# A change to a kernel

A Trainium2 kernel in raw Bass. Each change is traced through the code before it is run; then its result is given, and at the end why.

## The inputs

From the reference program:

~~~python
kernel_name = 'mk_xattn_seq_d2_seqx_r4_f3f353'
~~~

The reference program's inputs, by name, type and shape:

~~~text
x: float32 [8, 100, 512]
ctx_2048: float32 [8, 361, 512]
L0_xattn_w_q: float32 [512, 512]
L0_xattn_w_k: float32 [512, 512]
L0_xattn_w_v: float32 [512, 512]
L0_xattn_w_o: float32 [512, 512]
L0_xattn_alpha: float32 []
L1_xattn_ln1_scale: float32 [512]
L1_xattn_ln1_offset: float32 [512]
L1_xattn_wq1: float32 [512, 2048]
L1_xattn_bq1: float32 [2048]
L1_xattn_wk1: float32 [512, 2048]
L1_xattn_bk1: float32 [2048]
L1_xattn_wv1: float32 [512, 2048]
L1_xattn_bv1: float32 [2048]
L1_xattn_wo1: float32 [2048, 512]
L1_xattn_bo1: float32 [512]
L1_xattn_bias_k1: float32 [1, 1, 16, 128]
L1_xattn_bias_v1: float32 [1, 1, 16, 128]
L1_xattn_ln2_scale: float32 [512]
L1_xattn_ln2_offset: float32 [512]
L1_xattn_wq2: float32 [512, 2048]
L1_xattn_bq2: float32 [2048]
L1_xattn_wk2: float32 [512, 2048]
L1_xattn_bk2: float32 [2048]
L1_xattn_wv2: float32 [512, 2048]
L1_xattn_bv2: float32 [2048]
L1_xattn_wo2: float32 [2048, 512]
L1_xattn_bo2: float32 [512]
L1_xattn_bias_k2: float32 [1, 1, 16, 128]
L1_xattn_bias_v2: float32 [1, 1, 16, 128]
L1_xattn_ln_mlp_scale: float32 [512]
L1_xattn_ln_mlp_offset: float32 [512]
L1_xattn_w_fc1: float32 [512, 2048]
L1_xattn_b_fc1: float32 [2048]
L1_xattn_w_fc2: float32 [2048, 512]
L1_xattn_b_fc2: float32 [512]
~~~

## The kernel

This version passes the check below. Parts that the changes do not touch are left out, as marked.

~~~python
from contextlib import ExitStack
import numpy as np
import concourse.bass as bass
from concourse import mybir
F32 = mybir.dt.float32
F32R = mybir.dt.float32r
ACT = mybir.ActivationFunctionType
ALU = mybir.AluOpType
AX_X = mybir.AxisListType.X
P = 128
B, L, D = 8, 100, 512
S = 361
T = S + 1
H = 16
DC = D // P
HALVES = 2
TURNS = HALVES
NB = B // HALVES
N = NB * L
NQ = N // 2
CH = 121
CHUNKS = [(0, CH), (CH, CH), (2 * CH, T - 2 * CH)]
LAYERS = 2
FB = 16
EPS = 1e-5
HEAD_SCALE = float(P) ** -0.5
FULL_SCALE = float(D) ** -0.5
BQ, BK, BV, BIAS_K = range(4)
SCALE_COL, OFFSET_COL, RES_COL = range(3)
BLK = 125
SLOTS = 5
RING = SLOTS * L
BLOCKS = [(j * BLK, min(BLK, H * L - j * BLK)) for j in range(-(-H * L // BLK))]
UNITS = [(0, 1), (2, 3), (4, 5), (6, 7), (8, 9), (10, 11, 12)]
WIDE = 350
PT_STEP = BLK + 1
STEPS = [(k, b) for k in range(len(UNITS)) for b in range(NB)]
LATE = (2, 4)
ASIDE = (7, 12, 15)
PIECES = {
# ... lines 41 to 53 left out
PLACES = ["start"] + [(k, b, place) for k, b in STEPS for place in "amb"] + ["last turn", "last attend", "end"]
KINDS = "qkvo"
def pieces(place):
    return [(word[0], int(word[1:])) for word in PIECES.get(place, "").split()]
ORDER = [piece for place in PLACES for piece in pieces(place)]
W_AT = {piece: i for i, piece in enumerate(ORDER)}
OUTPUTS = {"q": 1, "k": DC, "v": 1, "o": DC}
R_AT = {piece: sum(OUTPUTS[kind] for kind, _ in ORDER[:i]) for i, piece in enumerate(ORDER)}
R_LAYER = sum(OUTPUTS[kind] for kind, _ in ORDER)
W_LAYER = len(ORDER)
WBUFS = 4
KEYS = 4
CTX_COLUMNS_AT = (5, 7, 9, 11)
CTX_ROWS_AT = (6, 8, 10, 12)
MEAN_AFTER, CENTRED_AFTER, SQUARED_AFTER, SQUARES_AFTER = 0, (1, 2), (2, 3), 3
ROOTS_AFTER, INVERTED_AFTER, SCALED_AFTER = 4, (6, 8), (10, 12)
STAGES = 2
TURNED = [(k, b, x) for k, b in STEPS for x in range(len(UNITS[k]))]
SCORED = sorted(TURNED, key=lambda at: (at[0], *((at[2], at[1]) if at[0] in LATE and at[1] < 2 else (2, at[1])), at[2]))
T_AT = {at: i for i, at in enumerate(TURNED)}
S_AT = {at: i for i, at in enumerate(SCORED)}
S_LAYER = len(S_AT)
PARTS = [2 if len(unit) == 2 else DC for unit in UNITS]
U_AT = {(k, b): sum(PARTS[kk] for kk, _ in STEPS[:i]) for i, (k, b) in enumerate(STEPS)}
U_LAYER = sum(PARTS[k] for k, _ in STEPS)
def made_in_order():
    def products(place):
        return [("y", R_AT[piece] + m) for piece in pieces(place) for m in range(OUTPUTS[piece[0]])]
    def attended(k, b):
        return [("u", U_AT[k, b] + part) for part in range(PARTS[k])]
    order, before = products("start"), []
    for k, b in STEPS:
        order += products((k, b, "a")) + products((k, b, "m")) + before + products((k, b, "b"))
        before = attended(k, b)
    return order + products("last turn") + products("last attend") + before + products("end")
MADE = made_in_order()
M_AT = {made: i for i, made in enumerate(MADE)}
MBUFS = 5
UNIT_OF = [next(k for k, unit in enumerate(UNITS) if sum(BLOCKS[unit[-1]]) >= (h + 1) * L) for h in range(H)]
def build(nc, xT_d, ctxT_d, ctx_d, l0w_d, alpha_d, head_w_d, cols_d, rows_d, norm_d, mlp_w_d, mlp_b_d, out_d):
    s0_d = nc.dram_tensor("s0_scratch", (H * N,), F32).ap()
    diff_d = nc.dram_tensor("diff_scratch", (LAYERS * H, P), F32).ap()
    dv_d = nc.dram_tensor("dv_scratch", (2, LAYERS * H * P), F32).ap()
    with ExitStack() as ctx:
        def sb(name, shape, dt=F32, stack=ctx):
            return stack.enter_context(nc.sbuf_tensor(name, shape, dt))
        def split(name, shape, stack=ctx):
            return sb(name + "_hi", shape, F32R, stack), sb(name + "_lo", shape, F32R, stack)
        def sem(name):
            return ctx.enter_context(nc.semaphore(name))
# ... lines 104 to 120 left out
        r_hi = sb("ctx_rows_hi", [P, NB * 3, D], F32R)
# ... lines 122 to 132 left out
        with ExitStack() as single:
# ... lines 134 to 136 left out
            with ExitStack() as batches:
                x1 = sb("x1", [P, DC, N], F32, batches)
                x1_hi, x1_lo = split("x1", [P, DC, N], batches)
                p0_hi, p0_lo = split("p0", [P, 2, 3, L], batches)
                u_rows = sb("u_rows", [P, 2, D], F32, batches)
                prob0 = sb("prob0", [P, 2, T], F32, batches)
                w0 = sb("w0", [P, DC, LAYERS * H], F32, batches)
            sb("l0w_space", [P, 4 * DC * D], F32, single)
            qk_hi, qk_lo = split("w_qk", [P, DC, D], single)
            vo_hi, vo_lo = split("w_vo", [P, DC, D], single)
# ... lines 147 to 171 left out
        aside_hi, aside_lo = split("aside", [P, N])
        with ExitStack() as before_layers:
            key_stage = sb("key_stage", [P, KEYS, D], F32, before_layers)
        w_hi, w_lo = zip(*[split(f"wbuf{j}", [P, D]) for j in range(WBUFS)])
        stage = [sb(f"stage{j}", [P, D]) for j in range(STAGES)]
        psum = ctx.enter_context(nc.psum_tensor("psum", [P, 8, 512], F32))
        bank = [psum[:, j, :] for j in range(8)]
        S_BANK, PT_BANK, M_BANK = 0, 2, 3
        def sems(names):
            return [sem(n) for n in names.split()]
        const_ready, const0, rows_clear = sems("const_ready const0 rows_clear")
        alpha_ld, cols_ld, mlp_b_ld = sems("alpha_ld cols_ld mlp_b_ld")
        x_ld = [sem(f"x_ld{j}") for j in range(2)]
# ... lines 185 to 187 left out
        l0w_ld = [sem(f"l0w_ld{j}") for j in range(2 * DC)]
        x_hi_s, x_lo_s, ct_hi_s, ct_lo_s, cr_hi_s, cr_lo_s = sems("x_hi_s x_lo_s ct_hi_s ct_lo_s cr_hi_s cr_lo_s")
        lw_mm, lw_hi, lw_lo, lq_mm, lq_hi, lq_lo, lr_mm, lr_hi, lr_done = sems(
            "lw_mm lw_hi lw_lo lq_mm lq_hi lq_lo lr_mm lr_hi lr_done")
        ls_mm, ls_max, ls_neg, ls_exp, ls_rcp, ls_norm = sems("ls_mm ls_max ls_neg ls_exp ls_rcp ls_norm")
        lp_mm, lp_hi, lp_lo, lu_mm, lu_copied, lt_mm, lu_hi, lu_lo = sems("lp_mm lp_hi lp_lo lu_mm lu_copied lt_mm lu_hi lu_lo")
        rows_ld, diff_s, diff_out, kw_s, kw_sum, w0_hi_s, w0_s, kdot_s, kdot_done, b0_mm, b0_s = sems(
            "rows_ld diff_s diff_out kw_s kw_sum w0_hi_s w0_s kdot_s kdot_done b0_mm b0_s")
# ... lines 196 to 210 left out
        def wait(eng, s, count):
            if count > 0:
                eng.wait_ge(s, count)
        def chunk(ap, c):
            return ap[:, c * P:(c + 1) * P]
        def attended(turn):
            return ((h_hi, h_lo), (x1_hi, x1_lo))[turn]
        def piece(n):
            return slice(n * NQ, (n + 1) * NQ)
        def batch(b):
            return slice(b * L, (b + 1) * L)
        def slot(h):
            return slice(h % SLOTS * L, (h % SLOTS + 1) * L)
        def columns(ap):
            return ap.rearrange("p (b q) -> p b q", q=L)
        def made_queries(h):
            if h in ASIDE:
                return columns(aside_hi[:, :]), columns(aside_lo[:, :])
            return a_hi[:, DC - 1, :, slot(h)], a_lo[:, DC - 1, :, slot(h)]
        def ring(f, rows):
            return slice(f % RING, f % RING + rows)
        def ring_parts(k):
            f0, f1 = BLOCKS[UNITS[k][0]][0], sum(BLOCKS[UNITS[k][-1]])
            turn = min(f1, (f0 // RING + 1) * RING)
            return [(0, turn - f0, ring(f0, turn - f0))] + [(turn - f0, f1 - f0, ring(turn, f1 - turn))] * (f1 > turn)
        def pt_columns(k, x):
            f0, rows = BLOCKS[UNITS[k][x]]
            start = f0 - BLOCKS[UNITS[k][0]][0]
            return slice(start, start + rows)
        def later_out(j, turn, m):
            n = (0, DC, 2 * DC)[j + turn] + m
            return n, bank[1 + n % 3][:, 0:N]
        def norm_at(half, l):
            return half * (LAYERS + 1) + l
        BETWEEN = norm_at(1, 0)
        def mean_of(j, n):
            return bank[5 + n if j == BETWEEN else n][:, 0:NQ]
        def var_of(j, n):
            return bank[5 + n][:, NQ:N] if j == BETWEEN else bank[2 + n][:, 0:NQ]
        def made_bank(kind, n):
            return bank[M_BANK + (M_AT[kind, n] + 2) % MBUFS]
        def n_pieces(j, n):
            return j * 2 + n + 1
        def n_chunks(j, n, c):
            return (j * 2 + n) * DC + c + 1
        def mlp_out(m):
            return bank[(2, 3, 4, 7)[m]][:, 0:N]
        block = ctx.enter_context(nc.Block())
        @block.sync
        def _(sp):
            def load_ctx_columns(use, b):
                sp.dma_start(c_in[:, :, b * T:(b + 1) * T], ctxT_d[use % TURNS * NB + b]).then_inc(ct_ld[b], 16)
            def load_ctx_rows(use, b):
                rows = ctx_d[use % TURNS * NB + b].rearrange("(t p) d -> p t d", p=CH)
                sp.dma_start(r_in[0:CH, 3 * b:3 * b + 3, :], rows).then_inc(cr_ld[b], 16)
            def load_stage(use, src):
                sp.dma_start(stage[use % STAGES][:, :], src).then_inc(stage_ld[use % STAGES], 16)
            def load_key_weights(i):
                wait(sp, kw_s, i - KEYS + 1)
                sp.dma_start(kb[:, i % KEYS, :], diff_d[i].partition_broadcast(P)).then_inc(kb_ld[i % KEYS], 16)
                sp.dma_start(key_stage[:, i % KEYS, :], head_w_d[i * 4 + KINDS.index("q")]).then_inc(kb_ld[i % KEYS], 16)
            sp.dma_start(xT[:, :, :], xT_d[0]).then_inc(x_ld[0], 16)
            load_ctx_columns(0, 0)
            load_ctx_rows(0, 0)
            sp.dma_start(rows_both[:, :, :, :], rows_d).then_inc(rows_ld, 16)
            sp.dma_start(cols[:, :, :], cols_d).then_inc(cols_ld, 16)
            sp.dma_start(norm_p[:, :, :, :], norm_d.rearrange("l p c k -> p l c k")).then_inc(norm_ld, 16)
            for b in range(1, NB):
                load_ctx_columns(0, b)
                load_ctx_rows(0, b)
            sp.wait_ge(diff_s, 1)
            sp.dma_start(diff_d, diff[:, 0, :]).then_inc(diff_out, 16)
            sp.wait_ge(dv_lo_s, 1)
            sp.dma_start(dv_d[0].rearrange("(h k) -> h k", k=P), dv_hi[:, :].bitcast(F32)).then_inc(dv_out, 16)
            sp.dma_start(dv_d[1].rearrange("(h k) -> h k", k=P), dv_lo[:, :].bitcast(F32)).then_inc(dv_out, 16)
            sp.wait_ge(diff_out, 16)
            for i in range(4):
                load_key_weights(i)
            sp.wait_ge(lw_mm, 8)
            sp.dma_start(x1[:, :, :], xT_d[1]).then_inc(x_ld[1], 16)
            sp.dma_start(alpha_col[:, :], alpha_d.partition_broadcast(P)).then_inc(alpha_ld, 16)
            sp.dma_start(mlp_b[:, :], mlp_b_d).then_inc(mlp_b_ld, 16)
            for i in range(4, 8):
                load_key_weights(i)
            for b in range(NB):
                sp.wait_ge(ls_mm, b + 1)
                load_ctx_columns(1, b)
                sp.wait_ge(lu_mm, b + 1)
                load_ctx_rows(1, b)
                load_key_weights(8 + 2 * b)
                load_key_weights(9 + 2 * b)
            for i in range(16, 25):
                load_key_weights(i)
            sp.wait_ge(lr_done, 2 * DC)
            sp.dma_start(out_d[1], xT[:, :, :]).then_inc(landed, 16)
            for i in range(25, LAYERS * H):
                load_key_weights(i)
            def load_weights(ph, i):
                kind, h = ORDER[i]
                wait(sp, stage_free, ph * W_LAYER + i - STAGES + 1)
                load_stage(ph * W_LAYER + i, head_w_d[((ph % LAYERS) * H + h) * 4 + KINDS.index(kind)])
# ... lines 312 to 369 left out
        def _(pool):
            def copy(out, in_):
                return nc.gpsimd.tensor_tensor(out, in_, zero_col[0:in_.shape[0], :].broadcast_to(tuple(in_.shape)), ALU.add)
# ... lines 373 to 377 left out
            def ctx_rows_lo(use, b):
                at = slice(3 * b, 3 * b + 3)
                pool.wait_ge(cr_hi_s, use * NB + b + 1)
                nc.gpsimd.tensor_tensor(r_lo[0:CH, at, :], r_in[0:CH, at, :], r_hi[0:CH, at, :].bitcast(F32),
                                        ALU.subtract).then_inc(cr_lo_s, 1)
            def key_diff():
                pool.wait_ge(rows_ld, 16)
                nc.gpsimd.tensor_tensor(diff[:, :, :], rows_both[:, :, 1, :], rows_both[:, :, 0, :], ALU.subtract)\
                  .then_inc(diff_s, 1)
                pool.wait_ge(diff_s, 1)
                copy(dv_hi[:, :], diff[:, 1, :]).then_inc(dv_hi_s, 1)
                pool.wait_ge(dv_hi_s, 1)
                nc.gpsimd.tensor_tensor(dv_lo[:, :], diff[:, 1, :], dv_hi[:, :].bitcast(F32), ALU.subtract)\
                  .then_inc(dv_lo_s, 1)
                pool.wait_ge(cols_ld, 16)
                nc.gpsimd.tensor_tensor(k_dot[:, :], cols[:, BIAS_K, :], cols[:, BK, :], ALU.subtract).then_inc(kdot_s, 1)
                pool.wait_ge(kdot_s, 1)
                nc.gpsimd.tensor_tensor(k_dot[:, :], k_dot[:, :], cols[:, BQ, :], ALU.mult).then_inc(kdot_done, 1)
            def key_weights(i):
                pool.wait_ge(kb_ld[i % KEYS], i // KEYS * 32 + 32)
                wait(pool, kw_sum, i - 1)
                nc.gpsimd.tensor_tensor(kw[:, i % 2, :, :], key_stage[:, i % KEYS, :].rearrange("p (c k) -> p c k", k=P),
                                        kb[:, i % KEYS, :].unsqueeze(1).broadcast_to((P, DC, P)), ALU.mult).then_inc(kw_s, 1)
            def split_weights(ph, i):
# ... lines 402 to 408 left out
                elif ph > 0:
                    user = ORDER[W_LAYER - WBUFS + i]
                    pool.wait_ge(y_mm, (ph - 1) * R_LAYER + R_AT[user] + OUTPUTS[user[0]])
                copy(hi, held).then_inc(w_hi_s, 1)
                pool.wait_ge(w_hi_s, ph * W_LAYER + i + 1)
                nc.gpsimd.tensor_tensor(lo, held, hi.bitcast(F32), ALU.subtract).then_inc(stage_free, 1)
            keys = iter(range(LAYERS * H))
            def some_key_weights(count):
                for _ in range(count):
                    key_weights(next(keys))
            key_diff()
            ctx_rows_lo(0, 0)
            ctx_rows_lo(0, 1)
            ctx_rows_lo(0, 2)
            some_key_weights(2)
            ctx_rows_lo(0, 3)
            some_key_weights(6)
            ctx_rows_lo(1, 0)
            some_key_weights(4)
            ctx_rows_lo(1, 1)
            some_key_weights(3)
            ctx_rows_lo(1, 2)
            some_key_weights(3)
            ctx_rows_lo(1, 3)
            some_key_weights(LAYERS * H - 18)
            for half in range(HALVES):
                for l in range(LAYERS):
                    ph = half * LAYERS + l
                    for i in range(W_LAYER):
                        if ph == 0 and i == WBUFS - 1:
                            pool.wait_ge(w0_s, LAYERS)
                            pool.wait_ge(dv_out, 32)
                            pool.wait_ge(lr_mm, 3 * DC)
                            nc.gpsimd.memset(dv3[:, :, :].bitcast(F32), 0.0).then_inc(rows_clear, 1)
                            nc.gpsimd.memset(pb3[:, :, :].bitcast(F32), 0.0).then_inc(rows_clear, 1)
                        split_weights(ph, i)
                pool.wait_ge(y_mm, ph * R_LAYER + R_AT["v", H - 1] + 1)
                def w1_low(k):
                    pool.wait_ge(w1_hi_s, half * FB + k + 1)
                    nc.gpsimd.tensor_tensor(w1_lo[:, k % 2, :], mlp_stage[k % 4][:, 0, :],
                                            w1_hi[:, k % 2, :].bitcast(F32), ALU.subtract).then_inc(w1_ready, 1)
# ... lines 450 to 465 left out
        def _(pe):
            def mm3(out, a_h, a_l, x_hi, x_lo, start=True, stop=True):
                pe.matmul(out, a_h, x_hi, start=start, stop=False)
                pe.matmul(out, a_h, x_lo, start=False, stop=False)
                return pe.matmul(out, a_l, x_hi, start=False, stop=stop)
            def product(out, a_h, a_l, x_hi, x_lo, before=lambda c: None):
                for c in range(DC):
                    before(c)
                    mm = mm3(out, a_h(c), a_l(c), x_hi(c), x_lo(c), start=(c == 0), stop=(c == DC - 1))
                return mm
            def key_bias():
                pe.wait_ge(kdot_done, 1)
                pe.wait_ge(lu_copied, TURNS * NB)
                for l in range(LAYERS):
                    mm = pe.matmul(bank[7][0:H, l:l + 1], k_dot[:, l * H:(l + 1) * H], mean_w[:, 0:1])
                mm.then_inc(b0_mm, 1)
            def single_head():
                for j in range(2):
                    for c in range(DC):
                        pe.wait_ge(l0w_ld[j * DC + c], 32)
                        for g in range(DC):
                            mm = pe.matmul(bank[j * DC + g], chunk(l0w[2 * j][:, c, :], g), l0w[2 * j + 1][:, c, :],
                                           start=(c == 0), stop=(c == DC - 1))
                            if c == DC - 1:
                                mm.then_inc(lw_mm, 1)
                def queries0():
                    pe.wait_ge(x_lo_s, 1)
                    pe.wait_ge(lw_lo, DC)
                    for m in range(DC):
                        product(bank[m][:, 0:N], lambda c: chunk(qk_hi[:, c, :], m), lambda c: chunk(qk_lo[:, c, :], m),
                                lambda c: h_hi[:, c, :], lambda c: h_lo[:, c, :]).then_inc(lq_mm, 1)
# ... lines 497 to 509 left out
                def scores0(g):
                    turn, b = divmod(g, NB)
                    pe.wait_ge(ct_lo_s, g + 1)
                    if turn == 1:
                        pe.wait_ge(lr_done, DC)
                    wait(pe, ls_exp, g - 1)
                    ctx_b = slice(b * T, (b + 1) * T)
                    product(bank[4 + g % 2][0:L, 0:T], lambda c: q2_hi[:, c, batch(b)], lambda c: q2_lo[:, c, batch(b)],
                            lambda c: c_hi[:, c, ctx_b], lambda c: c_lo[:, c, ctx_b]).then_inc(ls_mm, 1)
                def turn_probs0(g):
                    pe.wait_ge(ls_norm, g + 1)
                    wait(pe, lp_lo, g)
                    for t, (t0, rows) in enumerate(CHUNKS):
                        mm = pe.transpose(bank[6][0:rows, t * L:(t + 1) * L], prob0[0:L, g % 2, t0:t0 + rows], ident[0:L, 0:L])
                    mm.then_inc(lp_mm, 1)
                def attend0(g):
                    b = g % NB
                    pe.wait_ge(lp_lo, g + 1)
                    pe.wait_ge(cr_lo_s, g + 1)
                    wait(pe, lu_copied, g)
                    for t, (_, rows) in enumerate(CHUNKS):
                        mm = mm3(bank[7][0:L, :], p0_hi[0:rows, g % 2, t, :], p0_lo[0:rows, g % 2, t, :],
                                 r_hi[0:rows, 3 * b + t, :], r_lo[0:rows, 3 * b + t, :], start=(t == 0), stop=(t == 2))
                    mm.then_inc(lu_mm, 1)
                def turned(g):
                    pe.wait_ge(lu_copied, g + 1)
                    wait(pe, lu_lo, g)
                    for m in range(DC):
                        mm = pe.transpose(bank[0][:, m * L:(m + 1) * L], chunk(u_rows[0:L, g % 2, :], m), ident[0:L, 0:L])
                    mm.then_inc(lt_mm, 1)
                queries0()
                pe.wait_ge(lw_lo, 8)
                pe.wait_ge(lq_lo, DC)
                pe.wait_ge(const_ready, 3)
                scores0(0)
                scores0(1)
                for g in range(TURNS * NB):
                    turn, b = divmod(g, NB)
                    turn_probs0(g)
                    if b < 2:
# ... lines 550 to 584 left out
            def normed(j, n):
                return dict(x_hi=lambda c: h_hi[:, c, piece(n)], x_lo=lambda c: h_lo[:, c, piece(n)],
                            before=lambda c: pe.wait_ge(n_lo, n_chunks(j, n, c)))
# ... lines 588 to 605 left out
                def output(kind, h, m=0):
                    return free_bank("y", R_AT[kind, h] + m)[:, 0:N]
# ... lines 608 to 656 left out
                def run_pieces(place, start=0):
                    for kind, h in pieces(place)[start:]:
                        {"q": queries, "k": through_keys, "v": values, "o": project}[kind](h)
# ... lines 660 to 787 left out
        def _(act):
            def copy(out, in_):
                return nc.scalar.activation(out, in_, ACT.Copy)
            def ctx_columns_hi(use, b):
                ctx_b = slice(b * T, (b + 1) * T)
                act.wait_ge(ct_ld[b], use * 16 + 16)
                copy(c_hi[:, :, ctx_b], c_in[:, :, ctx_b]).then_inc(ct_hi_s, 1)
            def ctx_rows_hi(use, b):
                at = slice(3 * b, 3 * b + 3)
                act.wait_ge(cr_ld[b], use * 16 + 16)
                copy(r_hi[0:CH, at, :], r_in[0:CH, at, :]).then_inc(cr_hi_s, 1)
            def single_head():
                for j in range(2):
                    for c in range(DC):
                        act.dma_start(l0w[2 * j][:, c, :], l0w_d[2 * j, :, c, :]).then_inc(l0w_ld[j * DC + c], 16)
                        act.dma_start(l0w[2 * j + 1][:, c, :], l0w_d[2 * j + 1, :, c, :]).then_inc(l0w_ld[j * DC + c], 16)
                def weights_hi(j):
                    for g in range(j * DC, j * DC + DC):
                        act.wait_ge(lw_mm, g + 1)
                        copy((qk_hi, vo_hi)[j][:, g % DC, :], bank[g]).then_inc(lw_hi, 1)
                def queries0_hi(m):
                    act.wait_ge(lq_mm, m + 1)
                    copy(q2_hi[:, m, :], bank[m][:, 0:N]).then_inc(lq_hi, 1)
                def queries1_hi(m):
                    n, out = later_out(0, 0, m)
                    act.wait_ge(lr_mm, n + 1)
                    copy(q2_hi[:, m, :], out).then_inc(lr_hi, 1)
                def exp0(g):
                    act.wait_ge(ls_neg, g + 1)
                    wait(act, lp_mm, g - 1)
                    st = stats[0:L, g % 2, :]
                    nc.scalar.activation(prob0[0:L, g % 2, 1:T], bank[4 + g % 2][0:L, 1:T], ACT.Exp, bias=st[:, 1:2],
                                         scale=FULL_SCALE, accum_out=st[:, 2:3]).then_inc(ls_exp, 1)
                def probs0_hi(g):
                    act.wait_ge(lp_mm, g + 1)
                    wait(act, lu_mm, g - 1)
                    copy(p0_hi[0:CH, g % 2, :, :].rearrange("p t q -> p (t q)"), bank[6][0:CH, 0:3 * L]).then_inc(lp_hi, 1)
                def rows_of(g):
                    act.wait_ge(lu_mm, g + 1)
                    wait(act, lt_mm, g - 1)
                    copy(u_rows[0:L, g % 2, :], bank[7][0:L, :]).then_inc(lu_copied, 1)
                def turned_hi(g):
                    act.wait_ge(lt_mm, g + 1)
                    copy(attended(g // NB)[0][:, :, batch(g % NB)], bank[0][:, 0:DC * L].rearrange("p (m q) -> p m q", q=L))\
                        .then_inc(lu_hi, 1)
                act.wait_ge(x_ld[0], 16)
                copy(h_hi[:, :, :], xT[:, :, :]).then_inc(x_hi_s, 1)
                ctx_columns_hi(0, 0)
                ctx_rows_hi(0, 0)
                ctx_columns_hi(0, 1)
                weights_hi(0)
                ctx_rows_hi(0, 1)
                ctx_columns_hi(0, 2)
                weights_hi(1)
                queries0_hi(0)
                ctx_rows_hi(0, 2)
                queries0_hi(1)
                ctx_columns_hi(0, 3)
                queries0_hi(2)
                queries0_hi(3)
                ctx_rows_hi(0, 3)
                exp0(0)
                exp0(1)
                for g in range(TURNS * NB):
                    turn, b = divmod(g, NB)
                    probs0_hi(g)
                    if g == 0:
                        act.wait_ge(x_ld[1], 16)
                        copy(x1_hi[:, :, :], x1[:, :, :]).then_inc(x_hi_s, 1)
                    if b < 2:
                        exp0(g + 2)
                    elif turn == 0:
                        queries1_hi(b - 2)
                    if b > 0:
                        turned_hi(g - 1)
                    rows_of(g)
                    if g == 2:
                        ctx_columns_hi(1, 0)
                        ctx_rows_hi(1, 0)
                    if g == 3:
                        queries1_hi(2)
                        turned_hi(g)
                        ctx_columns_hi(1, 1)
                        queries1_hi(3)
                        ctx_rows_hi(1, 1)
                        exp0(4)
                        ctx_columns_hi(1, 2)
                        exp0(5)
                        ctx_columns_hi(1, 3)
                        ctx_rows_hi(1, 2)
                    if g == 4:
                        ctx_rows_hi(1, 3)
                turned_hi(7)
            def load_table(function):
                at = (ACT.Exp, ACT.Gelu, ACT.Sqrt).index(function)
                nc.scalar.activation(unused[:, at:at + 1], eps_col[:, :], function)
            def norm_squares(j, n):
                for c in range(DC):
                    act.wait_ge(n_cen, n_chunks(j, n, c))
                    nc.scalar.activation(sq[:, n, c, :], cen[:, n, c, :], ACT.Square).then_inc(n_sq, 1)
            def norm_roots(j):
                for n in range(2):
                    act.wait_ge(n_var, n_pieces(j, n))
                    nc.scalar.activation(var_of(j, n), var_of(j, n), ACT.Sqrt, bias=eps_col[:, :]).then_inc(n_sd, 1)
# ... lines 892 to 920 left out
                def bias_of(kind, h):
                    return cols[:, kind, l * H + h:l * H + h + 1]
                def queries_hi(h):
                    nc.scalar.activation(made_queries(h)[0], made("q", h), ACT.Identity, bias=bias_of(BQ, h))\
                        .then_inc(y_hi, 1)
# ... lines 926 to 929 left out
                def values_hi(h):
                    nc.scalar.activation(a_hi[:, 0, :, slot(h)], made("v", h), ACT.Identity, bias=bias_of(BV, h))\
                        .then_inc(y_hi, 1)
# ... lines 933 to 1073 left out
        def _(dve):
            sub = ALU.subtract
            def low(out, value, hi):
                return nc.vector.tensor_tensor(out, value, hi.bitcast(F32), sub)
            def low_biased(out, value, bias, hi):
                return nc.vector.scalar_tensor_tensor(out=out, in0=value, scalar=bias, in1=hi.bitcast(F32), op0=ALU.add,
                                                      op1=sub)
            def low_scaled(out, value, scale, hi):
                return nc.vector.scalar_tensor_tensor(out=out, in0=value, scalar=scale, in1=hi.bitcast(F32), op0=ALU.mult,
                                                      op1=sub)
            def ctx_columns_lo(use, b):
                dve.wait_ge(ct_hi_s, use * NB + b + 1)
                ctx_b = slice(b * T, (b + 1) * T)
                low(c_lo[:, :, ctx_b], c_in[:, :, ctx_b], c_hi[:, :, ctx_b]).then_inc(ct_lo_s, 1)
            def key_sums(i):
                dve.wait_ge(kw_s, i + 1)
                nc.vector.tensor_reduce(w0[:, :, i], kw[:, i % 2, :, :], AX_X, ALU.add).then_inc(kw_sum, 1)
            def key_parts():
                dve.wait_ge(kw_sum, LAYERS * H)
                nc.vector.tensor_copy(w0_hi[:, :, :], w0[:, :, :]).then_inc(w0_hi_s, 1)
                dve.wait_ge(w0_hi_s, 1)
                low(w0_lo[:, :, :], w0[:, :, :], w0_hi[:, :, :]).then_inc(w0_s, LAYERS)
            def single_head():
                def weights_lo(j):
                    for g in range(j * DC, j * DC + DC):
                        dve.wait_ge(lw_hi, g + 1)
                        low((qk_lo, vo_lo)[j][:, g % DC, :], bank[g], (qk_hi, vo_hi)[j][:, g % DC, :]).then_inc(lw_lo, 1)
                def queries0_lo(m):
                    dve.wait_ge(lq_hi, m + 1)
                    low(q2_lo[:, m, :], bank[m][:, 0:N], q2_hi[:, m, :]).then_inc(lq_lo, 1)
                def queries1_lo(m):
                    n, out = later_out(0, 0, m)
                    dve.wait_ge(lr_hi, n + 1)
                    low(q2_lo[:, m, :], out, q2_hi[:, m, :]).then_inc(lr_done, 1)
                def maxima0(g):
                    st = stats[0:L, g % 2, :]
                    dve.wait_ge(ls_mm, g + 1)
                    nc.vector.reduce_max(st[:, 0:1], bank[4 + g % 2][0:L, 1:T], AX_X).then_inc(ls_max, 1)
                    dve.wait_ge(ls_max, g + 1)
                    nc.vector.tensor_scalar(st[:, 1:2], st[:, 0:1], -FULL_SCALE, None, ALU.mult).then_inc(ls_neg, 1)
                def normalise0(g):
                    st = stats[0:L, g % 2, :]
                    p = prob0[0:L, g % 2, 1:T]
                    dve.wait_ge(ls_exp, g + 1)
                    nc.vector.reciprocal(st[:, 3:4], st[:, 2:3]).then_inc(ls_rcp, 1)
                    dve.wait_ge(ls_rcp, g + 1)
                    nc.vector.tensor_scalar(p, p, st[:, 3:4], None, ALU.mult).then_inc(ls_norm, 1)
                def probs0_lo(g):
                    dve.wait_ge(lp_hi, g + 1)
                    low(p0_lo[0:CH, g % 2, :, :].rearrange("p t q -> p (t q)"), bank[6][0:CH, 0:3 * L],
                        p0_hi[0:CH, g % 2, :, :].rearrange("p t q -> p (t q)")).then_inc(lp_lo, 1)
                def turned_lo(g):
                    u_hi, u_lo = attended(g // NB)
                    dve.wait_ge(lu_hi, g + 1)
                    low(u_lo[:, :, batch(g % NB)], bank[0][:, 0:DC * L].rearrange("p (m q) -> p m q", q=L),
                        u_hi[:, :, batch(g % NB)]).then_inc(lu_lo, 1)
                def residual(turn, m):
                    n, out = later_out(1, turn, m)
                    dve.wait_ge(lr_mm, n + 1)
                    nc.vector.scalar_tensor_tensor(out=xT[:, m, :], in0=out, scalar=alpha_col[:, 0:1],
                                                   in1=(xT, x1)[turn][:, m, :], op0=ALU.mult, op1=ALU.add)\
                        .then_inc(lr_done, 1)
                keys = iter(range(LAYERS * H))
                def some_key_sums(count):
                    for _ in range(count):
                        key_sums(next(keys))
                dve.wait_ge(x_hi_s, 1)
                low(h_lo[:, :, :], xT[:, :, :], h_hi[:, :, :]).then_inc(x_lo_s, 1)
                ctx_columns_lo(0, 0)
                ctx_columns_lo(0, 1)
                weights_lo(0)
                ctx_columns_lo(0, 2)
                weights_lo(1)
                queries0_lo(0)
                queries0_lo(1)
                ctx_columns_lo(0, 3)
                queries0_lo(2)
                queries0_lo(3)
                dve.wait_ge(lw_mm, 8)
                nc.vector.memset(prob0[:, :, 0:1], 0.0)
                maxima0(0)
                normalise0(0)
                maxima0(1)
                for g in range(TURNS * NB):
                    turn, b = divmod(g, NB)
                    if b < 2:
                        normalise0(g + 1)
                    probs0_lo(g)
                    if g == 0:
                        dve.wait_ge(x_hi_s, 2)
                        low(x1_lo[:, :, :], x1[:, :, :], x1_hi[:, :, :]).then_inc(x_lo_s, 1)
                    if b < 2:
                        maxima0(g + 2)
                        if b == 1:
# ... lines 1168 to 1171 left out
                        residual(0, b)
                    if b > 0:
                        turned_lo(g - 1)
                    if g < 3:
                        some_key_sums((2, 3, 3)[g])
                    if g == 2:
                        ctx_columns_lo(1, 0)
                    if g == 3:
                        queries1_lo(2)
                        turned_lo(g)
                        ctx_columns_lo(1, 1)
                        queries1_lo(3)
                        dve.wait_ge(alpha_ld, 16)
                        some_key_sums(3)
                        residual(0, 0)
                        maxima0(4)
                        normalise0(4)
                        residual(0, 1)
                        ctx_columns_lo(1, 2)
                        maxima0(5)
                        ctx_columns_lo(1, 3)
                        some_key_sums(2)
                    if 3 < g < 7:
                        some_key_sums(4)
                turned_lo(7)
                dve.wait_ge(landed, 16)
                for m in range(DC):
                    some_key_sums((2, 2, 2, 1)[m])
                    residual(1, m)
                key_parts()
            def norm_centre(j, x, n):
                dve.wait_ge(n_mean, n_pieces(j, n))
                for c in range(DC):
                    nc.vector.tensor_tensor(cen[:, n, c, :], x[:, c, piece(n)], mean_of(j, n), sub).then_inc(n_cen, 1)
            def norm_invert(j, n):
                dve.wait_ge(n_sd, n_pieces(j, n))
                nc.vector.reciprocal(var_of(j, n), var_of(j, n)).then_inc(n_rstd, 1)
# ... lines 1209 to 1236 left out
                def made(kind, h, m=0):
                    n = R_AT[kind, h] + m
                    return columns(made_bank("y", n)[:, 0:N])
                def hi_made(kind, h, m=0):
                    at = W_AT[kind, h]
                    dve.wait_ge(y_hi, ph * (R_LAYER - H * DC) + sum(OUTPUTS[x] for x, _ in ORDER[:at] if x != "o") + m + 1)
                def bias_of(kind, h):
                    return cols[:, kind, l * H + h:l * H + h + 1]
# ... lines 1245 to 1264 left out
                def run_pieces(place):
                    for kind, h in pieces(place):
                        {"q": queries_lo, "k": through_keys_lo, "v": values_lo, "o": add_output}[kind](h)
# ... lines 1268 to 1367 left out
                def gate_lo(fb):
                    dve.wait_ge(g_hi_s, half * FB + fb + 1)
                    low(g_lo[:, fb % 2, :], gelu[:, fb % 2, :], g_hi[:, fb % 2, :]).then_inc(g_lo_s, 1)
# ... lines 1371 to 1402 left out
def kernel(**inputs):
# ... lines 1404 to 1407 left out
    def rows(m):
        return np.moveaxis(m.reshape(m.shape[:-2] + (m.shape[-2] // P, P, m.shape[-1])), -3, -2)
    def head_cols(m):
        return rows(np.moveaxis(m.reshape(D, H, P), 1, 0)).reshape(H, P, D)
    def both(name):
        return np.stack([a[f"L1_xattn_{name}1"], a[f"L1_xattn_{name}2"]])
    def layer_w(i):
        w = {n: a[f"L1_xattn_{n}{i}"] for n in ("wq", "wk", "wv", "wo")}
        return np.stack([head_cols(w["wq"]), w["wk"].T.reshape(H, P, D), head_cols(w["wv"]), w["wo"].reshape(H, P, D)], 1)
    def norm_cols(*names):
        return np.stack([a[f"L1_xattn_{n}"].reshape(DC, P).T for n in names], 2)
# ... lines 1419 to 1440 left out
    for name, arr in arrays.items():
        feed[f"{name}_dram"] = np.ascontiguousarray(arr)
        args.append(nc.dram_tensor(f"{name}_dram", arr.shape, _mybir.dt.from_np(arr.dtype), kind="ExternalInput").ap())
    out = nc.dram_tensor("out_dram", (HALVES, P, DC, N), F32, kind="ExternalOutput").ap()
# ... lines 1445 to 1448 left out
~~~

## The check

Each version is built for the chip and then run in the instruction-level simulator with its race detector on. The run must end, and the outputs must be finite and agree with the reference within bounds. A version can fail by a data race, a semaphore race, a deadlock, NaN or inf, wrong values, a read of memory that it has not written, or a refusal by the build. The simulator fills memory that was never written with NaN and refuses most reads of bytes that still belong to an earlier tile.

## Change 1, to the kernel above

~~~diff
--- before.py
+++ after.py
@@ -139,8 +139,6 @@
                 x1_hi, x1_lo = split("x1", [P, DC, N], batches)
                 p0_hi, p0_lo = split("p0", [P, 2, 3, L], batches)
                 u_rows = sb("u_rows", [P, 2, D], F32, batches)
-                prob0 = sb("prob0", [P, 2, T], F32, batches)
-                w0 = sb("w0", [P, DC, LAYERS * H], F32, batches)
             sb("l0w_space", [P, 4 * DC * D], F32, single)
             qk_hi, qk_lo = split("w_qk", [P, DC, D], single)
             vo_hi, vo_lo = split("w_vo", [P, DC, D], single)
@@ -172,6 +170,9 @@
         aside_hi, aside_lo = split("aside", [P, N])
         with ExitStack() as before_layers:
             key_stage = sb("key_stage", [P, KEYS, D], F32, before_layers)
+            prob0 = sb("prob0", [P, 2, T], F32, before_layers)
+            sb("before_w0", [P, 2 * D - 2 * T], F32, before_layers)
+            w0 = sb("w0", [P, DC, LAYERS * H], F32, before_layers)
         w_hi, w_lo = zip(*[split(f"wbuf{j}", [P, D]) for j in range(WBUFS)])
         stage = [sb(f"stage{j}", [P, D]) for j in range(STAGES)]
         psum = ctx.enter_context(nc.psum_tensor("psum", [P, 8, 512], F32))
@@ -269,42 +270,60 @@
                 wait(sp, kw_s, i - KEYS + 1)
                 sp.dma_start(kb[:, i % KEYS, :], diff_d[i].partition_broadcast(P)).then_inc(kb_ld[i % KEYS], 16)
                 sp.dma_start(key_stage[:, i % KEYS, :], head_w_d[i * 4 + KINDS.index("q")]).then_inc(kb_ld[i % KEYS], 16)
+            sp.wait_ge(l0w_ld[0], 32)
             sp.dma_start(xT[:, :, :], xT_d[0]).then_inc(x_ld[0], 16)
-            load_ctx_columns(0, 0)
-            load_ctx_rows(0, 0)
             sp.dma_start(rows_both[:, :, :, :], rows_d).then_inc(rows_ld, 16)
             sp.dma_start(cols[:, :, :], cols_d).then_inc(cols_ld, 16)
             sp.dma_start(norm_p[:, :, :, :], norm_d.rearrange("l p c k -> p l c k")).then_inc(norm_ld, 16)
-            for b in range(1, NB):
-                load_ctx_columns(0, b)
-                load_ctx_rows(0, b)
+            sp.wait_ge(l0w_ld[DC - 1], 32)
+            load_ctx_columns(0, 0)
             sp.wait_ge(diff_s, 1)
             sp.dma_start(diff_d, diff[:, 0, :]).then_inc(diff_out, 16)
+            load_ctx_rows(0, 0)
+            load_ctx_columns(0, 1)
+            sp.wait_ge(diff_out, 16)
+            for i in range(4):
+                load_key_weights(i)
+            load_ctx_rows(0, 1)
+            load_ctx_columns(0, 2)
+            load_ctx_rows(0, 2)
+            load_ctx_columns(0, 3)
+            load_ctx_rows(0, 3)
             sp.wait_ge(dv_lo_s, 1)
             sp.dma_start(dv_d[0].rearrange("(h k) -> h k", k=P), dv_hi[:, :].bitcast(F32)).then_inc(dv_out, 16)
             sp.dma_start(dv_d[1].rearrange("(h k) -> h k", k=P), dv_lo[:, :].bitcast(F32)).then_inc(dv_out, 16)
-            sp.wait_ge(diff_out, 16)
-            for i in range(4):
+            for i in range(4, 8):
                 load_key_weights(i)
+            for b in range(2):
+                sp.wait_ge(ls_mm, b + 1)
+                load_ctx_columns(1, b)
             sp.wait_ge(lw_mm, 8)
             sp.dma_start(x1[:, :, :], xT_d[1]).then_inc(x_ld[1], 16)
             sp.dma_start(alpha_col[:, :], alpha_d.partition_broadcast(P)).then_inc(alpha_ld, 16)
             sp.dma_start(mlp_b[:, :], mlp_b_d).then_inc(mlp_b_ld, 16)
-            for i in range(4, 8):
-                load_key_weights(i)
-            for b in range(NB):
-                sp.wait_ge(ls_mm, b + 1)
-                load_ctx_columns(1, b)
-                sp.wait_ge(lu_mm, b + 1)
-                load_ctx_rows(1, b)
-                load_key_weights(8 + 2 * b)
-                load_key_weights(9 + 2 * b)
-            for i in range(16, 25):
-                load_key_weights(i)
+            keys = iter(range(8, LAYERS * H))
+            def some_key_weights(count):
+                for _ in range(count):
+                    load_key_weights(next(keys))
+            sp.wait_ge(ls_mm, 3)
+            load_ctx_columns(1, 2)
+            sp.wait_ge(lu_mm, 1)
+            load_ctx_rows(1, 0)
+            some_key_weights(2)
+            sp.wait_ge(ls_mm, 4)
+            load_ctx_columns(1, 3)
+            sp.wait_ge(lu_mm, 2)
+            load_ctx_rows(1, 1)
+            some_key_weights(3)
+            sp.wait_ge(lu_mm, 3)
+            load_ctx_rows(1, 2)
+            some_key_weights(3)
+            sp.wait_ge(lu_mm, 4)
+            load_ctx_rows(1, 3)
+            some_key_weights(12)
             sp.wait_ge(lr_done, 2 * DC)
             sp.dma_start(out_d[1], xT[:, :, :]).then_inc(landed, 16)
-            for i in range(25, LAYERS * H):
-                load_key_weights(i)
+            some_key_weights(4)
             def load_weights(ph, i):
                 kind, h = ORDER[i]
                 wait(sp, stage_free, ph * W_LAYER + i - STAGES + 1)
@@ -417,24 +436,29 @@
                 for _ in range(count):
                     key_weights(next(keys))
             key_diff()
+            some_key_weights(2)
             ctx_rows_lo(0, 0)
+            some_key_weights(2)
             ctx_rows_lo(0, 1)
+            some_key_weights(2)
             ctx_rows_lo(0, 2)
             some_key_weights(2)
             ctx_rows_lo(0, 3)
-            some_key_weights(6)
+            some_key_weights(4)
             ctx_rows_lo(1, 0)
             some_key_weights(4)
             ctx_rows_lo(1, 1)
-            some_key_weights(3)
+            some_key_weights(4)
             ctx_rows_lo(1, 2)
             some_key_weights(3)
             ctx_rows_lo(1, 3)
-            some_key_weights(LAYERS * H - 18)
+            some_key_weights(LAYERS * H - 23)
             for half in range(HALVES):
                 for l in range(LAYERS):
                     ph = half * LAYERS + l
                     for i in range(W_LAYER):
+                        if ph == 0 and i == WBUFS - 2:
+                            pool.wait_ge(lp_mm, TURNS * NB)
                         if ph == 0 and i == WBUFS - 1:
                             pool.wait_ge(w0_s, LAYERS)
                             pool.wait_ge(dv_out, 32)
@@ -480,14 +504,18 @@
                     mm = pe.matmul(bank[7][0:H, l:l + 1], k_dot[:, l * H:(l + 1) * H], mean_w[:, 0:1])
                 mm.then_inc(b0_mm, 1)
             def single_head():
-                for j in range(2):
+                for c in range(DC):
+                    pe.wait_ge(l0w_ld[c], 32)
+                    for g in range(DC):
+                        mm = pe.matmul(bank[g], chunk(l0w[0][:, c, :], g), l0w[1][:, c, :], start=(c == 0), stop=(c == DC - 1))
+                        if c == DC - 1:
+                            mm.then_inc(lw_mm, 1)
+                def value_weights(g):
                     for c in range(DC):
-                        pe.wait_ge(l0w_ld[j * DC + c], 32)
-                        for g in range(DC):
-                            mm = pe.matmul(bank[j * DC + g], chunk(l0w[2 * j][:, c, :], g), l0w[2 * j + 1][:, c, :],
-                                           start=(c == 0), stop=(c == DC - 1))
-                            if c == DC - 1:
-                                mm.then_inc(lw_mm, 1)
+                        pe.wait_ge(l0w_ld[DC + c], 32)
+                        mm = pe.matmul(bank[DC + g], chunk(l0w[2][:, c, :], g), l0w[3][:, c, :], start=(c == 0),
+                                       stop=(c == DC - 1))
+                    mm.then_inc(lw_mm, 1)
                 def queries0():
                     pe.wait_ge(x_lo_s, 1)
                     pe.wait_ge(lw_lo, DC)
@@ -513,11 +541,15 @@
                     if turn == 1:
                         pe.wait_ge(lr_done, DC)
                     wait(pe, ls_exp, g - 1)
+                    if g < 2:
+                        pe.wait_ge(lw_lo, DC + g + 1)
                     ctx_b = slice(b * T, (b + 1) * T)
                     product(bank[4 + g % 2][0:L, 0:T], lambda c: q2_hi[:, c, batch(b)], lambda c: q2_lo[:, c, batch(b)],
                             lambda c: c_hi[:, c, ctx_b], lambda c: c_lo[:, c, ctx_b]).then_inc(ls_mm, 1)
                 def turn_probs0(g):
                     pe.wait_ge(ls_norm, g + 1)
+                    if g == 0:
+                        pe.wait_ge(lw_lo, DC + 3)
                     wait(pe, lp_lo, g)
                     for t, (t0, rows) in enumerate(CHUNKS):
                         mm = pe.transpose(bank[6][0:rows, t * L:(t + 1) * L], prob0[0:L, g % 2, t0:t0 + rows], ident[0:L, 0:L])
@@ -526,6 +558,8 @@
                     b = g % NB
                     pe.wait_ge(lp_lo, g + 1)
                     pe.wait_ge(cr_lo_s, g + 1)
+                    if g == 0:
+                        pe.wait_ge(lw_lo, 2 * DC)
                     wait(pe, lu_copied, g)
                     for t, (_, rows) in enumerate(CHUNKS):
                         mm = mm3(bank[7][0:L, :], p0_hi[0:rows, g % 2, t, :], p0_lo[0:rows, g % 2, t, :],
@@ -537,12 +571,15 @@
                     for m in range(DC):
                         mm = pe.transpose(bank[0][:, m * L:(m + 1) * L], chunk(u_rows[0:L, g % 2, :], m), ident[0:L, 0:L])
                     mm.then_inc(lt_mm, 1)
+                value_weights(0)
                 queries0()
-                pe.wait_ge(lw_lo, 8)
+                value_weights(1)
                 pe.wait_ge(lq_lo, DC)
                 pe.wait_ge(const_ready, 3)
                 scores0(0)
                 scores0(1)
+                value_weights(2)
+                value_weights(3)
                 for g in range(TURNS * NB):
                     turn, b = divmod(g, NB)
                     turn_probs0(g)
@@ -801,10 +838,9 @@
                     for c in range(DC):
                         act.dma_start(l0w[2 * j][:, c, :], l0w_d[2 * j, :, c, :]).then_inc(l0w_ld[j * DC + c], 16)
                         act.dma_start(l0w[2 * j + 1][:, c, :], l0w_d[2 * j + 1, :, c, :]).then_inc(l0w_ld[j * DC + c], 16)
-                def weights_hi(j):
-                    for g in range(j * DC, j * DC + DC):
-                        act.wait_ge(lw_mm, g + 1)
-                        copy((qk_hi, vo_hi)[j][:, g % DC, :], bank[g]).then_inc(lw_hi, 1)
+                def weights_hi(j, g):
+                    act.wait_ge(lw_mm, j * DC + g + 1)
+                    copy((qk_hi, vo_hi)[j][:, g, :], bank[j * DC + g]).then_inc(lw_hi, 1)
                 def queries0_hi(m):
                     act.wait_ge(lq_mm, m + 1)
                     copy(q2_hi[:, m, :], bank[m][:, 0:N]).then_inc(lq_hi, 1)
@@ -833,27 +869,28 @@
                 act.wait_ge(x_ld[0], 16)
                 copy(h_hi[:, :, :], xT[:, :, :]).then_inc(x_hi_s, 1)
                 ctx_columns_hi(0, 0)
+                for g in range(DC):
+                    weights_hi(0, g)
                 ctx_rows_hi(0, 0)
+                weights_hi(1, 0)
                 ctx_columns_hi(0, 1)
-                weights_hi(0)
+                queries0_hi(0)
+                queries0_hi(1)
                 ctx_rows_hi(0, 1)
+                queries0_hi(2)
                 ctx_columns_hi(0, 2)
-                weights_hi(1)
-                queries0_hi(0)
+                queries0_hi(3)
                 ctx_rows_hi(0, 2)
-                queries0_hi(1)
+                weights_hi(1, 1)
                 ctx_columns_hi(0, 3)
-                queries0_hi(2)
-                queries0_hi(3)
-                ctx_rows_hi(0, 3)
                 exp0(0)
                 exp0(1)
+                weights_hi(1, 2)
+                ctx_rows_hi(0, 3)
+                weights_hi(1, 3)
                 for g in range(TURNS * NB):
                     turn, b = divmod(g, NB)
                     probs0_hi(g)
-                    if g == 0:
-                        act.wait_ge(x_ld[1], 16)
-                        copy(x1_hi[:, :, :], x1[:, :, :]).then_inc(x_hi_s, 1)
                     if b < 2:
                         exp0(g + 2)
                     elif turn == 0:
@@ -861,21 +898,25 @@
                     if b > 0:
                         turned_hi(g - 1)
                     rows_of(g)
+                    if g == 1:
+                        act.wait_ge(x_ld[1], 16)
+                        copy(x1_hi[:, :, :], x1[:, :, :]).then_inc(x_hi_s, 1)
+                        ctx_columns_hi(1, 0)
                     if g == 2:
-                        ctx_columns_hi(1, 0)
+                        ctx_columns_hi(1, 1)
                         ctx_rows_hi(1, 0)
                     if g == 3:
+                        ctx_columns_hi(1, 2)
                         queries1_hi(2)
                         turned_hi(g)
-                        ctx_columns_hi(1, 1)
+                        ctx_rows_hi(1, 1)
                         queries1_hi(3)
-                        ctx_rows_hi(1, 1)
                         exp0(4)
-                        ctx_columns_hi(1, 2)
                         exp0(5)
+                    if g == 4:
                         ctx_columns_hi(1, 3)
                         ctx_rows_hi(1, 2)
-                    if g == 4:
+                    if g == 5:
                         ctx_rows_hi(1, 3)
                 turned_hi(7)
             def load_table(function):
@@ -1094,10 +1135,9 @@
                 dve.wait_ge(w0_hi_s, 1)
                 low(w0_lo[:, :, :], w0[:, :, :], w0_hi[:, :, :]).then_inc(w0_s, LAYERS)
             def single_head():
-                def weights_lo(j):
-                    for g in range(j * DC, j * DC + DC):
-                        dve.wait_ge(lw_hi, g + 1)
-                        low((qk_lo, vo_lo)[j][:, g % DC, :], bank[g], (qk_hi, vo_hi)[j][:, g % DC, :]).then_inc(lw_lo, 1)
+                def weights_lo(j, g):
+                    dve.wait_ge(lw_hi, j * DC + g + 1)
+                    low((qk_lo, vo_lo)[j][:, g, :], bank[j * DC + g], (qk_hi, vo_hi)[j][:, g, :]).then_inc(lw_lo, 1)
                 def queries0_lo(m):
                     dve.wait_ge(lq_hi, m + 1)
                     low(q2_lo[:, m, :], bank[m][:, 0:N], q2_hi[:, m, :]).then_inc(lq_lo, 1)
@@ -1139,29 +1179,34 @@
                         key_sums(next(keys))
                 dve.wait_ge(x_hi_s, 1)
                 low(h_lo[:, :, :], xT[:, :, :], h_hi[:, :, :]).then_inc(x_lo_s, 1)
+                nc.vector.memset(prob0[:, :, 0:1], 0.0)
                 ctx_columns_lo(0, 0)
+                for g in range(DC):
+                    weights_lo(0, g)
+                some_key_sums(2)
+                weights_lo(1, 0)
                 ctx_columns_lo(0, 1)
-                weights_lo(0)
+                queries0_lo(0)
+                some_key_sums(1)
+                queries0_lo(1)
+                some_key_sums(2)
+                queries0_lo(2)
                 ctx_columns_lo(0, 2)
-                weights_lo(1)
-                queries0_lo(0)
-                queries0_lo(1)
+                queries0_lo(3)
+                some_key_sums(2)
+                weights_lo(1, 1)
+                maxima0(0)
                 ctx_columns_lo(0, 3)
-                queries0_lo(2)
-                queries0_lo(3)
-                dve.wait_ge(lw_mm, 8)
-                nc.vector.memset(prob0[:, :, 0:1], 0.0)
-                maxima0(0)
                 normalise0(0)
                 maxima0(1)
+                weights_lo(1, 2)
+                some_key_sums(1)
+                weights_lo(1, 3)
                 for g in range(TURNS * NB):
                     turn, b = divmod(g, NB)
                     if b < 2:
                         normalise0(g + 1)
                     probs0_lo(g)
-                    if g == 0:
-                        dve.wait_ge(x_hi_s, 2)
-                        low(x1_lo[:, :, :], x1[:, :, :], x1_hi[:, :, :]).then_inc(x_lo_s, 1)
                     if b < 2:
                         maxima0(g + 2)
                         if b == 1:
@@ -1172,31 +1217,34 @@
                         residual(0, b)
                     if b > 0:
                         turned_lo(g - 1)
+                    if g == 1:
+                        dve.wait_ge(x_hi_s, 2)
+                        low(x1_lo[:, :, :], x1[:, :, :], x1_hi[:, :, :]).then_inc(x_lo_s, 1)
+                        ctx_columns_lo(1, 0)
                     if g < 3:
                         some_key_sums((2, 3, 3)[g])
                     if g == 2:
-                        ctx_columns_lo(1, 0)
+                        ctx_columns_lo(1, 1)
                     if g == 3:
+                        ctx_columns_lo(1, 2)
                         queries1_lo(2)
                         turned_lo(g)
-                        ctx_columns_lo(1, 1)
                         queries1_lo(3)
                         dve.wait_ge(alpha_ld, 16)
-                        some_key_sums(3)
+                        some_key_sums(4)
                         residual(0, 0)
                         maxima0(4)
                         normalise0(4)
                         residual(0, 1)
-                        ctx_columns_lo(1, 2)
                         maxima0(5)
+                    if g == 4:
                         ctx_columns_lo(1, 3)
-                        some_key_sums(2)
                     if 3 < g < 7:
-                        some_key_sums(4)
+                        some_key_sums(3)
                 turned_lo(7)
                 dve.wait_ge(landed, 16)
                 for m in range(DC):
-                    some_key_sums((2, 2, 2, 1)[m])
+                    some_key_sums((1, 1, 1, 0)[m])
                     residual(1, m)
                 key_parts()
             def norm_centre(j, x, n):
~~~

### Trace

1. Hunks in order.
 - SBUF: `prob0` and `w0` leave `batches` (over `l0w_space`) for `before_layers` (over `wbuf*`), with pad `before_w0`.
 - SP: the loads are reordered. The `xT` load waits for `l0w_ld[0]`, `ctx` loads interleave with key weights, and an iterator covers 8..31.
 - Pool: `key_weights` interleave differently with `ctx_rows_lo`, and `lp_mm` is awaited at `i == WBUFS - 2`.
 - PE: `value_weights(g)` (banks 4..7) is spread around `queries0` and `scores0`, with new `lw_lo` waits.
 - ACT: `weights_hi(j, g)` goes one chunk at a time. The `x1` split moves to g == 1, and the turn-1 `ctx` copies move.
 - DVE: `weights_lo(j, g)` likewise. The `prob0` memset moves early, `key_sums` start before the loop, and the `x1` low part and turn-1 columns move.

2. Do `prob0` and `w0` fit and stay clear of the `wbuf` tiles? In floats per partition, `key_stage` is 4*512 = 2048, covering wbuf0 and wbuf1. `prob0` is 2*362 = 724 and the pad is 1024-724 = 300, covering wbuf2 hi and lo. `w0` is 4*32 = 128, inside wbuf3_hi. Split 2 waits `lp_mm` >= 8, meaning every transpose that reads `prob0` is done. Split 3 waits `w0_s`, raised after the last read of `w0`. Column 0 is written by the DVE memset, columns 1..361 by `exp0`. The lines `pool.wait_ge(lp_mm, TURNS * NB)` and `pool.wait_ge(w0_s, LAYERS)` close this.

3. With the wait on `lw_mm` 8 gone from DVE, can anything overwrite `l0w` while PE still reads it? ACT runs `weights_hi(1, 3)` (`lw_mm` >= 8) before `probs0_hi(0)`, and DVE runs `weights_lo(1, 3)` before `probs0_lo(0)`. SP keeps `sp.wait_ge(lw_mm, 8)` before the `x1` load. The `batches` area is safe.

4. PSUM banks 4..7. `scores0(0)` waits `lw_lo` 5 before bank 4, and `scores0(1)` waits 6 before bank 5. `turn_probs0(0)` waits 7 before bank 6, and `attend0(0)` waits 8 before bank 7. `lw_lo` follows DVE's read, which itself followed ACT's through `lw_hi`. So each old tenant is fully read. The accumulation groups open with `start=(c == 0)` in separate banks.

5. Are turn-1 columns loaded over live data? `load_ctx_columns(1, b)` follows `ls_mm` >= b+1, and `scores0(b)` had waited `ct_lo_s` >= b+1. `load_ctx_rows(1, b)` follows `lu_mm` >= b+1, and `attend0(b)` had waited `cr_lo_s`. Both are ordered.

6. Totals of the key chain.
 - SP: 4+4+2+3+3+12+4 = 32.
 - Pool: 2+2+2+2+4+4+4+3 = 23, then 9, giving 32.
 - DVE: 2+1+2+2+1 = 8 before the loop, then 2+3+3 = 8, 4 at g == 3, 3*3 = 9 for g = 4..6, and 1+1+1 = 3, giving 32.

 The totals agree. Since the printed DVE sums already exhaust the iterator, the left-out DVE lines hold no further key sums.

7. Totals say nothing about interleaving, so the first trips are run. Pool order: K0 K1, rows(0,0), K2 K3, rows(0,1), K4 K5, rows(0,2), K6 K7, rows(0,3), K8..K11, rows(1,0), K12..K15. DVE before the loop takes S0..S7. S0 and S1 follow `weights_lo(0, 3)`. S2 needs K2 after rows(0,0), which ACT raises right after `weights_hi(0, 3)`. S3 and S4 need rows(0,1), raised after `queries0_hi(1)`. S5 and S6 need rows(0,2), raised after `queries0_hi(3)`, which depends only on `lq_mm`. S7 needs only K7 in the same group. SP loads 4..7 need `kw_s` up to 4. The prologue runs.

8. g = 0: DVE does `normalise0(1)`, `probs0_lo(0)`, `maxima0(2)`, then S8 and S9. K8 follows rows(0,3), which ACT copies before the loop. Loads 8 and 9 follow `ls_mm` 3 and `lu_mm` 1. `attend0(0)` needs `lp_lo` 1, `cr_lo_s` 1 and `lw_lo` 8, all already reached. This trip passes.

9. g = 1: `some_key_sums((2, 3, 3)[g])` takes three, S10, S11 and S12. S10 and S11 need K10 and K11, in the K8..K11 group. S12 executes `dve.wait_ge(kw_s, i + 1)` with i = 12, that is `kw_s` >= 13. Is K12 reachable at that moment?

10. Pool runs `ctx_rows_lo(1, 0)` before K12. It does `pool.wait_ge(cr_hi_s, use * NB + b + 1)` = 5. The first four increments are `ctx_rows_hi(0, 0..3)`. The fifth is ACT's `ctx_rows_hi(1, 0)`, which stands under `if g == 2:`, after `rows_of(2)`.

11. `rows_of(2)` does `act.wait_ge(lu_mm, g + 1)` = 3, raised by `attend0(2)`. That waits `pe.wait_ge(lp_lo, g + 1)` = 3, raised by DVE's `probs0_lo(2)`, which stands in trip g = 2, behind S12 on the same in-order DVE queue. The Trainium skill gives VectorE, ScalarE and GpSimdE strict FIFO queues.

12. The ring is closed: DVE S12 <- Pool K12 <- Pool rows(1,0) <- ACT rows(1,0) <- ACT `rows_of(2)` <- PE `attend0(2)` <- DVE `probs0_lo(2)` <- DVE S12. Could a left-out line break it? PE lines 550 to 584 place the calls. `attend0` and its `lp_lo` wait are printed. The left-out DVE lines 1168 to 1171 lie inside the per-trip branch; a `probs0_lo(2)` there would be in addition to the loop's own call. No printed line supplies another source for any link.

13. As a count check, the old order had eight Pool keys (2+6) before rows(1,0) and eight DVE sums through g = 2, so S7 needed only K7. Now Pool has twelve before it, while DVE wants thirteen by the end of g = 1. The mismatch is one key.

14. Remaining places: the `x1` split at g == 1 is consumed through `x_lo_s`, whose wait in `queries1` is left out. `ctx_columns_hi(1, 3)` at g == 4 comes before the `exp0(7)` of g == 5. SP's wait on `lr_done` 8 precedes only loads 28..31, and residuals 0..3 come by g == 3. No earlier fault appears there.

15. Weighing: memory moves, banks and reload guards all close by named waits. The cycle of step 12 involves only program order and fixed semaphore counts, so it is met on every schedule in trip g = 1. The forecast is a hang, with DVE stopped at `kw_s` 13 and Pool at `cr_hi_s` 5.

Verdict before the run: it deadlocks (chance of passing: 4 in 100).

### Result

The version deadlocked.

~~~text
DeadlockException: Deadlock detected!
simulate(): machine quiescent with 18 timeline(s) still parked — deadlock:
  core 0 I-1004: parked on SemWait { wait: SyncWait { sync_type: semaphore, id: 129, ant_name: Some("cr_hi_s"), wait_mode: sem_ge_imm, wait_value: Some(5), wait_reg: None }, receive_overhead_ns: 35 }
  core 0 I-124: parked on SemWait { wait: SyncWait { sync_type: semaphore, id: 149, ant_name: Some("lu_mm"), wait_mode: sem_ge_imm, wait_value: Some(3), wait_reg: None }, receive_overhead_ns: 0 }
  core 0 I-16949: parked on SemWait { wait: SyncWait { sync_type: semaphore, id: 149, ant_name: Some("lu_mm"), wait_mode: sem_ge_imm, wait_value: Some(3), wait_reg: None }, receive_overhead_ns: 4 }
  core 0 I-20611: parked on SemWait { wait: SyncWait { sync_type: semaphore, id: 157, ant_name: Some("kw_s"), wait_mode: sem_ge_imm, wait_value: Some(13), wait_reg: None }, receive_overhead_ns: 7 }
[cut]
~~~

## Trying a fix

Step 12 found it: `kw_s` 13 is S12, `cr_hi_s` 5 is Pool's `ctx_rows_lo(1, 0)`; the message is cut. The tuple `(2, 3, 3)` over-asks. SP preloads 28 keys before `lr_done` 8, yet DVE takes 29 by g = 6: likely another ring. Moving one sum past `landed` cures both.

~~~diff
--- before.py
+++ after.py
@@ -1223,5 +1223,5 @@
                         ctx_columns_lo(1, 0)
                     if g < 3:
-                        some_key_sums((2, 3, 3)[g])
+                        some_key_sums((2, 2, 3)[g])
                     if g == 2:
                         ctx_columns_lo(1, 1)
@@ -1245,5 +1245,5 @@
                 dve.wait_ge(landed, 16)
                 for m in range(DC):
-                    some_key_sums((1, 1, 1, 0)[m])
+                    some_key_sums((1, 1, 1, 1)[m])
                     residual(1, m)
                 key_parts()
~~~

Trip 1 now ends at S11, inside Pool's K8..K11. S12 follows `probs0_lo(2)`, so `attend0(2)` can release rows(1,0). By g = 6 the sums are 8+7+4+9 = 28, equal to SP's loads before `lr_done` 8; four more follow `landed`, giving 32. The later row copies follow the `probs0_lo` calls they need. The left-out PE order before `attend0(2)` is the main risk, with races that the hang hid. Chance of passing: 84 in 100.

The patched version passed the check.

The run confirms that the two edits together give a version that ends with values within bounds; it was not run on a chip. The patch cures the fault by changing where DVE consumes key sums. It gives up a little of the early summing: trip 1 takes one sum fewer, and one more waits behind `landed`. The second ring, argued from a left-out residual branch, was not run alone, so that it existed is likely, not proven.

## Why change 1 failed

The rule, from the code and the skill's strict FIFO for VectorE, ScalarE and GpSimdE: a fixed-count wait deadlocks when an increment that it needs lies behind it, in its own queue or through other in-order queues. Before the change, the sums that DVE took through trip 2 needed only keys that Pool made ahead of its first turn-1 row wait, so none of them hung on a later trip. A chip would hang too, since the cycle needs only in-order queues and fixed counts.

The trace in hindsight. Steps 9 to 12 decided it. What step 12 says of PE lines 550 to 584 rests on lines that are not printed; the parked waits on `kw_s` 13, `cr_hi_s` 5 and `lu_mm` 3 bear its ring out. Step 14 is false where it says "residuals 0..3 come by g == 3": the printed trip 3 holds `residual(0, 0)` and `residual(0, 1)`; the others come from `residual(0, b)` in a partly left-out branch, likely trips 6 and 7. That reading hides a likely second deadlock, later than the reported one, at S28 in trip 6; the patched version takes that sum after `landed`. Step 14 also left `queries1` open; the passing run shows no fault there. Step 7 is partly false: K3 stands before rows(0,1) and K5 before rows(0,2) on Pool, so S3 needs no more than rows(0,0) and S5 no more than rows(0,1). Its conclusion that the prologue runs is unaffected.

To carry over. When producer and consumer calls are regrouped across in-order queues, compare running counts at every intervening wait, not totals alone, and do so on each feeding queue, here Pool's rows wait and SP's `lr_done` wait.
